# A change to a kernel

A Trainium2 kernel in raw Bass. Each change is traced through the code before it is run; then its result is given, and at the end why.

## The inputs

From the reference program:

~~~python
kernel_name = 'mk_macaron_d1_jaxref_r8_b32a26'
_drawn_inputs = setup_inputs
def setup_inputs(seed: int=0):
    np.random.seed(seed)
    _w = jnp.asarray
    def _L0_attn_setup():
        import jax, jax.numpy as jnp
        import numpy as np
        D_MODEL = 256
        N_HEADS = 16
        HEAD_DIM = D_MODEL // N_HEADS
        ROPE_THETA = 10000.0
        BATCH = 2
        SEQ_LEN = 256
        def _apply_rope(x):
            S = x.shape[2]
            inv_freq = 1.0 / ROPE_THETA ** (jnp.arange(0, HEAD_DIM, 2, dtype=jnp.float32) / HEAD_DIM)
            t = jnp.arange(S, dtype=jnp.float32)
            freqs = jnp.outer(t, inv_freq)
            cos = jnp.cos(freqs)
            sin = jnp.sin(freqs)
            x1 = x[..., 0::2]
            x2 = x[..., 1::2]
            rot = jnp.stack([x1 * cos - x2 * sin, x1 * sin + x2 * cos], axis=-1)
            return rot.reshape(x.shape)
        key = jax.random.key(seed)
        ks = jax.random.split(key, 5)
        scale = 1.0 / np.sqrt(D_MODEL)
        x = jax.random.normal(ks[0], (BATCH, SEQ_LEN, D_MODEL), dtype=jnp.float32)
        Wq = jax.random.normal(ks[1], (D_MODEL, D_MODEL), dtype=jnp.float32) * scale
        Wk = jax.random.normal(ks[2], (D_MODEL, D_MODEL), dtype=jnp.float32) * scale
        Wv = jax.random.normal(ks[3], (D_MODEL, D_MODEL), dtype=jnp.float32) * scale
        Wo = jax.random.normal(ks[4], (D_MODEL, D_MODEL), dtype=jnp.float32) * scale
        return {'x': x, 'Wq': Wq, 'Wk': Wk, 'Wv': Wv, 'Wo': Wo}
    _L0_attn_in = _L0_attn_setup()
    def _L0_ffn_setup():
        import jax, jax.numpy as jnp
        import numpy as np
        EPS = 1e-08
        def _bit_quant(w):
            scale = jnp.maximum(jnp.mean(jnp.abs(w)), EPS)
            w_ternary = jnp.clip(jnp.round(w / scale), -1.0, 1.0)
            return w + jax.lax.stop_gradient(w_ternary - w)
        key = jax.random.key(seed)
        k = jax.random.split(key, 5)
        emb, dff = (256, 1024)
        B, S = (4, 256)
        x = jax.random.normal(k[0], (B, S, emb), dtype=jnp.float32)
        w1 = jax.random.normal(k[1], (dff, emb), dtype=jnp.float32) * 0.02
        b1 = jax.random.normal(k[2], (dff,), dtype=jnp.float32) * 0.02
        w2 = jax.random.normal(k[3], (emb, dff), dtype=jnp.float32) * 0.02
        b2 = jax.random.normal(k[4], (emb,), dtype=jnp.float32) * 0.02
        return {'x': x, 'w1': w1, 'b1': b1, 'w2': w2, 'b2': b2}
    _L0_ffn_in = _L0_ffn_setup()
    _d = {'L0_attn_x': _L0_attn_in['x'], 'L0_attn_Wq': _L0_attn_in['Wq'], 'L0_attn_Wk': _L0_attn_in['Wk'], 'L0_attn_Wv': _L0_attn_in['Wv'], 'L0_attn_Wo': _L0_attn_in['Wo'], 'L0_ffn_w1': _L0_ffn_in['w1'], 'L0_ffn_b1': _L0_ffn_in['b1'], 'L0_ffn_w2': _L0_ffn_in['w2'], 'L0_ffn_b2': _L0_ffn_in['b2']}
    _x0 = _d['L0_attn_x']
    _d['L0_attn_x'] = jax.random.normal(jax.random.fold_in(jax.random.key(seed), 1), (16, 256, 256), dtype=_x0.dtype)
    del _x0
    return _d
def setup_inputs(seed=0):
    import zlib
    import numpy as np
    out = dict(_drawn_inputs(seed))
    spreads = {}
    factors = {'L0_attn_Wq': 8.0,
     'L0_attn_Wk': 8.0,
     'L0_attn_Wv': 8.0,
     'L0_attn_Wo': 8.0,
     'L0_ffn_b1': 8.0,
     'L0_ffn_b2': 200.0}
    for name, (base, spread) in spreads.items():
        noise = np.random.default_rng([zlib.crc32(name.encode()), seed]).standard_normal(out[name].shape)
        drawn = base * np.exp(spread * noise) if base else spread * noise
        out[name] = jnp.asarray(drawn.astype(out[name].dtype))
    for name, factor in factors.items():
        out[name] = (out[name] * factor).astype(out[name].dtype)
    return out
~~~

## The kernel

This version passes the check below. Parts that the changes do not touch are left out, as marked.

~~~python
import concourse.bass as bass
from concourse import mybir
from contextlib import ExitStack
import numpy as np
F32 = mybir.dt.float32
F32R = mybir.dt.float32r
BF16 = mybir.dt.bfloat16
ALU = mybir.AluOpType
ACT = mybir.ActivationFunctionType
AX = mybir.AxisListType
P = 128
BATCH, SEQ, D, F, HEADS = 16, 256, 256, 1024, 16
HD = D // HEADS
KC = D // P
FC = F // P
TILES = BATCH * SEQ // P
CT = 4
CHUNKS = TILES // CT
LAST = CHUNKS - 1
CN = CT * P
QT = SEQ // P
GROUPS = HEADS // 4
BY_ACT = (0, 2, 4)
BY_DVE = (1, 3, 5, 6, 7)
LN_EPS = 1e-5
QUANT_EPS = 1e-8
MASKED = -1e30
PARTS = 3
SPLIT = 6 * HD
ROWS = SPLIT + PARTS
def macaron_kernel(nc, x, w1t, b1, w2t, b2, wqk, wv, wo, rope_cos, rope_sin, out):
    ctx = ExitStack()
    with ctx:
        def sb(name, shape, dt=F32):
            return ctx.enter_context(nc.sbuf_tensor(name, shape, dt))
        def bank(name):
            return ctx.enter_context(nc.psum_tensor(name, [P, 512], F32))
        def sem(name):
            return ctx.enter_context(nc.semaphore(name))
        banks = [bank(f"bank{i}") for i in range(8)]
        scratch = nc.dram_tensor("qk_parts", (BATCH, PARTS, 2, 2, HD // 2, HEADS, SEQ), BF16, kind="Internal").ap()
        res = sb("res", [P, TILES, D])
        w1q = sb("w1q", [P, KC, F], F32R)
        w2q = sb("w2q", [P, FC, D], F32R)
        b1c = sb("b1c", [P, FC])
        b2h = sb("b2h", [P, D])
        wqk_hi, wqk_lo = sb("wqk_hi", [P, KC, 2 * D], F32R), sb("wqk_lo", [P, KC, 2 * D], F32R)
        wv_hi, wv_lo = sb("wv_hi", [P, KC, D], F32R), sb("wv_lo", [P, KC, D], F32R)
        wo_hi, wo_lo = sb("wo_hi", [P, KC, D], F32R), sb("wo_lo", [P, KC, D], F32R)
        cos_t = sb("cos_t", [P, SEQ])
        sin_t = sb("sin_t", [P, 2, SEQ])
        ident = sb("ident", [P, P])
        ident_b = sb("ident_b", [P, P], BF16)
        mask_qk = sb("mask_qk", [P, 4, P], BF16)
        mask_kq = sb("mask_kq", [P, 4, P], BF16)
        ones_mean = sb("ones_mean", [P, P])
        ones_rows = sb("ones_rows", [PARTS, SEQ], BF16)
        pad_cols = sb("pad_cols", [P, HD])
        stats = sb("stats", [P, CT, 6])
        both = sb("both", [P, CT, 2])
        apart = sb("apart", [P, CT])
        variance = sb("variance", [P, CT])
        mean = sb("mean", [P, CT])
        minus_half = sb("minus_half", [P, CT])
        rstd = sb("rstd", [P, CT])
        xn = sb("xn", [P, CT, D])
        xt_hi, xt_lo = sb("xt_hi", [P, KC, CN], F32R), sb("xt_lo", [P, KC, CN], F32R)
        wsum = sb("wsum", [P, 32])
        wsum2 = sb("wsum2", [P, 4])
        wtot = sb("wtot", [P, 2])
        thr = sb("thr", [P, 2, 2])
        w1_in, w2_in = [sem(f"w1_in{k}") for k in range(KC)], sem("w2_in")
        bias_in, attw_in, x_in = sem("bias_in"), sem("attw_in"), sem("x_in")
        const_ready, b2_ready = sem("const_ready"), sem("b2_ready")
        s_fold, s_fold2, s_tot, s_mean, s_thr, s_low1, s_low, s_quant = (sem(n) for n in (
            "w1_fold", "w2_fold", "w_tot", "w_mean", "w_thr", "w1_low", "w2_low", "w_quant"))
        s_whi, s_wlo = sem("s_whi"), sem("s_wlo")
        ln_stat, ln_mom, ln_rstd, xn_ready = (sem(n) for n in (
            "ln_stat", "ln_mom", "ln_rstd", "xn_ready"))
        xt_ps, xt_hi_s, xt_lo_s = sem("xt_ps"), sem("xt_hi_s"), sem("xt_lo_s")
# ... lines 81 to 98 left out
        def moments(pool, n):
            pool.wait_ge(ln_stat, CT * n + CT)
            normaliser(pool, ln_mom, ln_rstd, n, CT)
# ... lines 102 to 109 left out
        def transpose_x(pe, n):
            pe.wait_ge(xn_ready, CT * n + CT)
            pe.wait_ge(xt_lo_s, KC * n)
            for k in range(KC):
                for t in range(CT):
                    last = nc.tensor.transpose(banks[k][:, t * P:(t + 1) * P], xn[:, t, k * P:(k + 1) * P], ident[:])
                last.then_inc(xt_ps, 1)
        def round_xt(act, n):
            for k in range(KC):
                act.wait_ge(xt_ps, KC * n + k + 1)
                nc.scalar.copy(xt_hi[:, k, :], banks[k][:]).then_inc(xt_hi_s, 1)
# ... lines 121 to 139 left out
        def feed_forward(phase):
# ... lines 141 to 143 left out
            with nc.sbuf_tensor(f"g{phase}", [P, FC, CN], F32) as g, \
                    nc.sbuf_tensor(f"g_hi{phase}", [P, FC, CN], F32R) as g_hi, \
                    nc.sbuf_tensor(f"g_lo{phase}", [P, FC, CN], F32R) as g_lo, ExitStack() as staging:
                if phase == 0:
                    def st(name, shape):
                        return staging.enter_context(nc.sbuf_tensor(name, shape, F32))
                    w1f, w2f, b2f = st("w1f", [P, KC, F]), st("w2f", [P, FC, D]), st("b2f", [P, D])
                    wqk_f, wv_f, wo_f = st("wqk_f", [P, KC, 2 * D]), st("wv_f", [P, KC, D]), st("wo_f", [P, KC, D])
                    raw = [w1f[:].rearrange("p c f -> p (c f)"), w2f[:].rearrange("p c f -> p (c f)")]
                    tern = [w1q[:].rearrange("p c f -> p (c f)"), w2q[:].rearrange("p c f -> p (c f)")]
                    att_weights = ((wqk_hi, wqk_lo, wqk_f, wqk), (wv_hi, wv_lo, wv_f, wv), (wo_hi, wo_lo, wo_f, wo))
                block = staging.enter_context(nc.Block())
                def threshold(m):
                    nc.vector.wait_ge(s_mean, m + 1)
                    nc.vector.tensor_scalar(thr[:, m, 0:1], y_bank[m][:, 0:1], QUANT_EPS, 0.5, ALU.max, ALU.mult).then_inc(s_thr, 1)
                    nc.vector.wait_ge(s_thr, 2 * m + 1)
                    nc.vector.tensor_scalar(thr[:, m, 1:2], thr[:, m, 0:1], -1.0, None, ALU.mult).then_inc(s_thr, 1)
                @block.sync
                def _(sp):
                    if phase == 0:
                        def load_x(c):
                            sp.dma_start(res[:, bass.ts(c, CT), :], x[bass.ts(c, CN), :].rearrange("(t p) d -> p t d", p=P))\
                              .then_inc(x_in, 16)
                        load_x(0)
                        for k in range(2):
                            sp.dma_start(w1f[:, k, :], w1t[k * P:(k + 1) * P, :]).then_inc(w1_in[k], 16)
                        w2v = w2t.rearrange("(c p) f -> p c f", p=P)
                        for k in range(2):
                            sp.dma_start(w2f[:, 4 * k:4 * k + 4, :], w2v[:, 4 * k:4 * k + 4, :]).then_inc(w2_in, 16)
                        for _, _, full, src in att_weights:
                            sp.dma_start(full[:], src.rearrange("(c p) f -> p c f", p=P)).then_inc(attw_in, 16)
                        sp.dma_start(cos_t[:], rope_cos).then_inc(attw_in, 16)
                        sp.dma_start(sin_t[:], rope_sin).then_inc(attw_in, 16)
                        with sp.Fori(1, CHUNKS) as c:
                            sp.wait_ge(x_in, 16 * c)
                            load_x(c)
                        sp.wait_ge(attw_in, 80)
                    else:
                        with sp.Fori(0, CHUNKS) as c:
                            sp.wait_ge(y_done, CT * (base + c) + CT + 2)
                            sp.dma_start(out[bass.ts(c, CN), :].rearrange("(t p) d -> p t d", p=P), res[:, bass.ts(c, CT), :])\
                              .then_inc(out_s, 16)
                        sp.wait_ge(out_s, 16 * CHUNKS)
                @block.gpsimd
                def _(pool):
                    if phase == 0:
                        constants(pool)
                        moments(pool, 0)
                        pool.wait_ge(bias_in, 32)
                        pool.tensor_scalar(b2h[:], b2f[:], 0.5, None, ALU.mult).then_inc(b2_ready, 1)
                        pool.wait_ge(s_thr, 4)
                        for k in range(4):
                            pool.tensor_scalar(tern[1][:, k * 512:(k + 1) * 512], raw[1][:, k * 512:(k + 1) * 512],
                                               thr[:, 1, 1:2], None, ALU.is_lt).then_inc(s_low, 1)
                        pool.wait_ge(b2_ready, 1)
                    def residual(c):
                        pool.wait_ge(xn_ready, CT * (norm + c) + CT)
                        pool.tensor_tensor(res[:, bass.ts(c, CT), :], res[:, bass.ts(c, CT), :],
                                           b2h[:].unsqueeze(1).broadcast_to([P, CT, D]), ALU.add).then_inc(xb_ready, 1)
                    residual(0)
                    with pool.Fori(1, CHUNKS) as c:
                        moments(pool, c + norm)
                        residual(c)
                    if phase == 0:
                        moments(pool, CHUNKS)
                        for n, (hi, lo, full, _) in enumerate(att_weights):
                            pool.wait_ge(s_whi, n + 1)
                            pool.tensor_tensor(lo[:], full[:], hi[:].bitcast(F32), ALU.subtract).then_inc(s_wlo, 1)
                        pool.wait_ge(s_wlo, len(att_weights))
                @block.vector
                def _(dve):
                    if phase == 0:
# ... lines 216 to 252 left out
                    def chunk(c, following):
                        gc, n = c + base, c + norm + 1
                        first = phase == 0 and isinstance(c, int) and c == 0
                        if following is not None:
                            if phase == 0 and (first or not isinstance(c, int)):
                                dve.wait_ge(x_in, 16 * c + 32)
                            ln_stats(following)
                        for f in range(FC):
                            if f in BY_DVE:
                                dve.wait_ge(g_ready, 4 + FC * gc + f + 1)
                                nc.vector.tensor_copy(g_hi[:, f, :], g[:, f, :]).then_inc(ghi_s, 1)
                            if f > 0:
                                if first and f % 2 == 1:
                                    ternary_w2(f // 2)
                                low_part(gc, f - 1)
                        low_part(gc, FC - 1)
                        if following is not None:
                            ln_apply(dve, following, n)
                        dve.wait_ge(xb_ready, gc + 1)
                        for t in range(CT):
                            if t == 2 and following is not None:
                                split_xt(dve, n)
                            dve.wait_ge(y_ready, CT * gc + t + 1)
                            nc.vector.scalar_tensor_tensor(res[:, CT * c + t, :], y_bank[t % 2][:, 0:D], 0.5,
                                                           res[:, CT * c + t, :], ALU.mult, ALU.add).then_inc(y_done, 1)
# ... lines 278 to 284 left out
                def _(act):
                    act.preload_act_table(ACT.Gelu)
                    if phase == 0:
                        act.sem_inc(g_ready, 4)
                        with nc.allow_non_contiguous_dma(reason="b1 is 4 KiB in all"):
                            act.dma_start(b1c[:], b1.rearrange("(c p) -> p c", p=P)).then_inc(bias_in, 16)
                        act.dma_start(b2f[:], b2.partition_broadcast(P)).then_inc(bias_in, 16)
                    def chunk(c, more):
                        gc = c + base
                        for f in range(FC):
                            act.wait_ge(h_ready, FC * gc + f + 1)
                            nc.scalar.activation(g[:, f, :], h_bank[f % 4][:], ACT.Gelu, bias=b1c[:, f:f + 1]).then_inc(g_ready, 1)
                            if f - 1 in BY_ACT:
                                act.wait_ge(g_ready, 4 + FC * gc + f)
                                nc.scalar.copy(g_hi[:, f - 1, :], g[:, f - 1, :]).then_inc(ghi_act, 1)
                        if more:
                            round_xt(act, c + norm + 1)
                    if phase == 0:
                        act.wait_ge(w2_in, 32)
                        for k in range(4):
                            nc.scalar.activation(g[:, k, :], raw[1][:, k * 512:(k + 1) * 512], ACT.Abs,
                                                 accum_out=wsum2[:, k:k + 1]).then_inc(s_fold2, 1)
                        round_xt(act, 0)
                        act.wait_ge(attw_in, 80)
                        for hi, _, full, _ in att_weights:
                            nc.scalar.copy(hi[:], full[:]).then_inc(s_whi, 1)
                        act.wait_ge(bias_in, 32)
                        act.wait_ge(s_fold2, 4)
                    with act.Fori(0, LAST) as c:
                        chunk(c, True)
                    chunk(LAST, phase == 0)
                @block.tensor
                def _(pe):
                    def chunk(c, more):
                        gc = c + base
                        n = c + norm
                        first = phase == 0 and isinstance(c, int) and c == 0
                        pe.wait_ge(xt_hi_s, KC * n + KC)
                        pe.wait_ge(xt_lo_s, KC * n + KC)
                        for f in range(FC):
                            if f == FC // 2 and first:
                                pe.wait_ge(s_quant, 2)
                            pe.wait_ge(g_ready, FC * gc + f + 1)
                            for i, (k, part) in enumerate((k, part) for part in (xt_hi, xt_lo) for k in range(KC)):
                                last = nc.tensor.matmul(h_bank[f % 4][:], w1q[:, k, f * P:(f + 1) * P], part[:, k, :],
                                                        start=i == 0, stop=i == 2 * KC - 1)
                            last.then_inc(h_ready, 1)
                        for t in range(CT):
                            if t == 2 and more:
                                transpose_x(pe, n + 1)
                            if t == 0 and first:
                                pe.wait_ge(s_quant, 3)
                            pe.wait_ge(y_done, CT * gc + t + 1)
                            for f in range(FC):
                                if t == 0 and first:
                                    pe.wait_ge(s_quant, 3 + f // 2)
                                if t == 0:
                                    pe.wait_ge(glo_s, FC * gc + f + 1)
                                for part in (g_hi, g_lo):
                                    last = nc.tensor.matmul(y_bank[t % 2][:, 0:D], part[:, f, t * P:(t + 1) * P], w2q[:, f, :],
                                                            start=f == 0 and part is g_hi, stop=f == FC - 1 and part is g_lo)
                            last.then_inc(y_ready, 1)
                    if phase == 0:
                        pe.wait_ge(const_ready, 13)
                        for m in range(2):
                            pe.wait_ge(s_tot, m + 1)
                            nc.tensor.matmul(y_bank[m][:, 0:1], ones_mean[:], wtot[:, m:m + 1], start=True, stop=True)\
                              .then_inc(s_mean, 1)
                            if m == 0:
                                transpose_x(pe, 0)
                        pe.wait_ge(s_quant, 1)
                        chunk(0, True)
                    with pe.Fori(1 - phase, LAST) as c:
                        chunk(c, True)
                    chunk(LAST, phase == 0)
        feed_forward(0)
        with nc.sbuf_tensor("v_all", [P, TILES, D], F32) as v_all, ExitStack() as heads:
            q6, k6 = ([heads.enter_context(nc.sbuf_tensor(f"{n}6_{p}", [ROWS, HEADS, SEQ], BF16)) for p in range(2)] for n in "qk")
            v_pad = [heads.enter_context(nc.sbuf_tensor(f"v_pad{p}", [P, QT, HEADS, 32], F32)) for p in range(2)]
            loaded = [[sem(f"att_loaded{p}{h}") for h in range(2)] for p in range(2)]
            before = project(nc, heads, sem, banks, scratch, res, v_all, wqk_hi, wqk_lo, wv_hi, wv_lo, cos_t, sin_t, ident, ident_b,
                    stats, normaliser, mean, rstd, xn, xt_hi, xt_lo, q6, k6, v_pad, loaded, pad_cols, ones_rows)
            attend(nc, before, sem, banks, scratch, res, v_all, wo_hi, wo_lo, ident, ident_b, mask_qk, mask_kq, q6, k6, v_pad, loaded,
                   CHUNKS + 1, moments, ln_stats, ln_apply, transpose_x, round_xt, split_xt)
        feed_forward(1)
Q_RUNS = ((0, 0, 2), (2, 0, 3), (5, 0, 1))
K_RUNS = ((0, 0, 3), (3, 0, 1), (4, 0, 2))
LOADS = 16 * (len(Q_RUNS) + len(K_RUNS))
def load_heads(sp, scratch, q6, k6, loaded, at, par, half):
    heads = slice(8 * half, 8 * half + 8)
    for buf, qk, runs in ((q6, 0, Q_RUNS), (k6, 1, K_RUNS)):
        for slot, part, n in runs:
            sp.dma_start(buf[par][slot * HD:(slot + n) * HD, heads, :].rearrange("r h s -> r (h s)"),
                         scratch[at, part:part + n, qk, :, :, heads, :].rearrange("a e d h s -> (a e d) (h s)")
                         if n == 1 else scratch[at, part:part + n, qk, :, :, heads, :].rearrange("a e d h s -> a (e d) (h s)"))\
              .then_inc(loaded[par][half], 16)
def project(nc, ctx, sem, banks, scratch, res, v_all, wqk_hi, wqk_lo, wv_hi, wv_lo, cos_t, sin_t, ident, ident_b,
            stats, normaliser, mean, rstd, xn, xt_hi, xt_lo, q6, k6, v_pad, loaded, pad_cols, ones_rows):
    (stat_s, mom_s, rstd_s, xn_s, xt_ps, hi_s, lo_s, qk_ready, v_ready, rope_s, rot_s, top_s,
     rest_s, mid_s, low_s, v_done, ones_in) = (sem("qkv_" + n) for n in (
        "stat", "mom", "rstd", "xn", "xt_ps", "hi", "lo", "qk_ready", "v_ready", "rope", "rot", "top",
        "rest", "mid", "low", "v_done", "ones_in"))
    stored = [sem(f"qkv_stored{p}") for p in range(2)]
    xt_bank, qk_bank, v_bank = banks[0], (banks[1:3], banks[3:5]), banks[5:7]
    PAIRS = BATCH // 2
# ... lines 390 to 397 left out
    def known(b, least, most):
        return not isinstance(b, int) or least <= b <= most
    def four(name):
        return ctx.enter_context(nc.sbuf_tensor(name, [P, 2, 2 * SEQ], F32))
    by_cos, by_sin, rot, rest = four("by_cos"), four("by_sin"), four("rot"), [four(f"rest{p}") for p in range(2)]
    parts = [ctx.enter_context(nc.sbuf_tensor(f"parts{p}", [P, PARTS, 2, 2 * SEQ], BF16)) for p in range(2)]
    xt = [(xt_hi[:, :, k * SEQ:(k + 1) * SEQ], xt_lo[:, :, k * SEQ:(k + 1) * SEQ]) for k in range(2)]
    xt_view = xt_bank[:].rearrange("p (k n) -> p k n", k=KC)
    def project_vector(dve):
        def statistics(pair):
            for t in range(CT):
                nc.vector.bn_stats(stats[:, t, :], res[:, CT * pair + t, :]).then_inc(stat_s, 1)
        def normalise(b, par, pair):
            dve.wait_ge(rstd_s, 2 * pair)
            for t in range(QT):
                n = QT * par + t
                nc.vector.tensor_scalar(xn[:, n, :], res[:, QT * b + t, :], mean[:, n:n + 1], rstd[:, n:n + 1],
                                        ALU.subtract, ALU.mult).then_inc(xn_s, 1)
        def low_xt(b, par):
            dve.wait_ge(hi_s, b - 1)
            nc.vector.tensor_tensor(xt[par][1], xt_view, xt[par][0].bitcast(F32), ALU.subtract).then_inc(lo_s, 1)
        def take_rest(b, par):
            for t in range(2):
                dve.wait_ge(top_s, 2 * b + t + 1)
                nc.vector.tensor_tensor(rest[par][:, t, :], rot[:, t, :], parts[par][:, 0, t, :], ALU.subtract).then_inc(rest_s, 1)
        def rotate(b, par):
            for t in range(2):
                dve.wait_ge(qk_ready, 2 * b + t + 1)
                q = qk_bank[par][t][:].rearrange("p (e s) -> p e s", e=2)
                nc.vector.tensor_tensor(by_cos[:, t, :].rearrange("p (e s) -> p e s", e=2), q,
                                        cos_t[:].unsqueeze(1).broadcast_to([P, 2, SEQ]), ALU.mult)
                for e in range(2):
                    last = nc.vector.tensor_tensor(by_sin[:, t, e * SEQ:(e + 1) * SEQ], q[:, 1 - e, :], sin_t[:, e, :], ALU.mult)
                last.then_inc(rope_s, 1)
        def body(b, par, pair):
            if known(b, 1, BATCH):
                take_rest(b - 1, 1 - par)
            if known(b, 1, BATCH - 2):
                low_xt(b + 1, 1 - par)
            rotate(b, par)
            if isinstance(b, int) and b == 0:
                normalise(2, 0, 1)
            if known(b, 0, BATCH - 4):
                normalise(b + 3, 1 - par, pair + 1 + par)
            if par == 0 and known(b, 0, BATCH - 6):
                statistics(pair + 2)
        statistics(1)
        steady(dve, body)
        take_rest(BATCH - 1, 1)
    def project_gpsimd(pool):
        def moments(pair):
            pool.wait_ge(stat_s, CT * pair)
            normaliser(pool, mom_s, rstd_s, pair - 1, CT)
# ... lines 451 to 454 left out
        def body(b, par, pair):
            for t in range(2):
                pool.wait_ge(rope_s, 2 * b + t + 1)
                pool.tensor_tensor(rot[:, t, :], by_cos[:, t, :], by_sin[:, t, :], ALU.add).then_inc(rot_s, 1)
            if known(b, 1, BATCH):
                low(b - 1, 1 - par)
            if par == 0 and known(b, 0, BATCH - 6):
                moments(pair + 2)
# ... lines 463 to 465 left out
    def project_scalar(act):
        def round_xt(b, par):
            act.wait_ge(xt_ps, b - 1)
            nc.scalar.copy(xt[par][0], xt_view).then_inc(hi_s, 1)
        def middle(b, par):
            for t in range(2):
                act.wait_ge(rest_s, 2 * b + t + 1)
                nc.scalar.copy(parts[par][:, 1, t, :], rest[par][:, t, :]).then_inc(mid_s, 1)
        def body(b, par, pair):
            if known(b, 1, BATCH - 2):
                round_xt(b + 1, 1 - par)
            if known(b, 1, BATCH):
                middle(b - 1, 1 - par)
            act.wait_ge(v_ready, b + 1)
            nc.scalar.copy(v_all[:, bass.ts(b, QT), :].rearrange("p t d -> p (t d)"), v_bank[par][:]).then_inc(v_done, 1)
            if known(b, 2, BATCH):
                act.wait_ge(stored[par], 16 * pair)
            for t in range(2):
                act.wait_ge(rot_s, 2 * b + t + 1)
                nc.scalar.copy(parts[par][:, 0, t, :], rot[:, t, :]).then_inc(top_s, 1)
# ... lines 486 to 490 left out
    def project_tensor(pe):
        def transpose_x(b, par):
            pe.wait_ge(xn_s, QT * (b - 1))
            if known(b, 3, BATCH):
                pe.wait_ge(lo_s, b - 2)
            for k in range(KC):
                for t in range(QT):
                    last = nc.tensor.transpose(xt_bank[:, k * SEQ + t * P:k * SEQ + (t + 1) * P],
                                               xn[:, QT * par + t, k * P:(k + 1) * P], ident[:])
            last.then_inc(xt_ps, 1)
        passes = [(k, a, w) for a, w in ((0, 0), (0, 1), (1, 0)) for k in range(KC)]
        def body(b, par, pair):
            if known(b, 2, BATCH - 2):
                transpose_x(b + 1, 1 - par)
            if known(b, 2, BATCH):
                pe.wait_ge(hi_s, b - 1)
                pe.wait_ge(lo_s, b - 1)
            for t in range(2):
                if known(b, 2, BATCH):
                    pe.wait_ge(rope_s, 2 * (b - 2) + t + 1)
                for e in range(2):
                    for n, (k, a, w) in enumerate(passes):
                        last = nc.tensor.matmul(qk_bank[par][t][:, e * SEQ:(e + 1) * SEQ],
                                                (wqk_hi, wqk_lo)[w][:, k, (2 * t + e) * P:(2 * t + e + 1) * P],
                                                xt[par][a][:, k, :], start=n == 0, stop=n == len(passes) - 1)
                last.then_inc(qk_ready, 1)
            if known(b, 2, BATCH):
                pe.wait_ge(v_done, b - 1)
            for t in range(QT):
                for n, (k, a, w) in enumerate(passes):
                    last = nc.tensor.matmul(v_bank[par][:, t * D:(t + 1) * D], xt[par][a][:, k, t * P:(t + 1) * P],
                                            (wv_hi, wv_lo)[w][:, k, :], start=n == 0, stop=n == len(passes) - 1)
            last.then_inc(v_ready, 1)
            if isinstance(b, int) and b == 1:
                transpose_x(2, 0)
# ... lines 526 to 536 left out
        for par in range(2):
# ... lines 538 to 544 left out
        for par in range(2):
            sp.wait_ge(stored[par], 16 * PAIRS)
    return (project_sync, project_gpsimd, project_vector, project_scalar, project_tensor), by_cos, by_sin, rope_s, v_done
def attend(nc, before, sem, banks, scratch, res, v_all, wo_hi, wo_lo, ident, ident_b, mask_qk, mask_kq, q6, k6, v_pad, loaded,
           following, moments, ln_stats, ln_apply, transpose_x, round_xt, split_xt):
    U = 3 * GROUPS
    HALF = HEADS // 2
    s_ring, t_ring, o_bank, turn_bank, out_bank = banks[0:2], banks[2:4], banks[4:6], banks[6], banks[7]
    (s_ready, s_done, max_s, t_ready, t_done, pv_done, o_copied, turned, normed, att_ps, att_hi_s, att_lo_s,
     wo_ready, wo_done, mt_ps, mt_sb, vp_ready, den_s, zeroed) = (sem("att_" + n) for n in (
        "s_ready", "s_done", "max", "t_ready", "t_done", "pv_done", "o_copied", "turned", "normed", "att_ps", "att_hi",
        "att_lo", "wo_ready", "wo_done", "mt_ps", "mt_sb", "vp_ready", "den", "zeroed"))
    (project_sync, project_gpsimd, project_vector, project_scalar, project_tensor), by_cos, by_sin, rope_s, v_done = before
    m_loaded = [[sem(f"att_m_loaded{p}{h}") for h in range(2)] for p in range(2)]
    with ExitStack() as ctx:
        def sb(name, shape, dt=F32):
            return ctx.enter_context(nc.sbuf_tensor(name, shape, dt))
        probs = [sb(f"probs{p}", [P, 4 * SEQ + 4 * P]) for p in range(2)]
        rden = sb("rden", [P, QT, 4])
        att = by_cos[:, 0, :].rearrange("p (t d) -> p t d", t=QT)
        o_sb = [by_sin[:, p, 0:SEQ] for p in range(2)]
        att_hi, att_lo = sb("att_hi_t", [P, KC, SEQ], F32R), sb("att_lo_t", [P, KC, SEQ], F32R)
        mx = sb("mx", [P, 2, QT, HALF])
        neg, neg_rest = sb("neg", [P, QT, HALF]), sb("neg_rest", [P, QT, HALF])
        m_parts = sb("m_parts", [P, QT, P // HALF, HALF], BF16)
# ... lines 570 to 624 left out
        def _(sp):
            def T(b, g, u):
                if u == 2 and g % 2 == 1 and b.refill:
                    sp.wait_ge(t_ready, U * b.at + 3 * g + 3)
                    load_heads(sp, scratch, q6, k6, loaded, b.at + 2, b.par, g // 2)
            def MT(b, half):
                sp.wait_ge(mt_sb, 2 * b.at + half + 1)
                for j in range(PARTS):
                    sp.dma_start(q6[b.par][SPLIT + j:SPLIT + j + 1, HALF * half:HALF * half + HALF, :],
                                 mt[half][j * HALF:(j + 1) * HALF, :]).then_inc(m_loaded[b.par][half], 16)
            project_sync(sp)
            schedule(nothing, T, nothing, MT, nothing, nothing, nothing, nothing, nothing, sp.Fori)
# ... lines 637 to 662 left out
            def NEXT(g):
                if g == 0:
                    moments(pool, following)
# ... lines 666 to 672 left out
        def _(dve):
# ... lines 674 to 685 left out
            def OT(b, g):
# ... lines 687 to 692 left out
                nc.vector.tensor_tensor(att[:, :, 4 * HD * g:4 * HD * (g + 1)].rearrange("p t (j e) -> p t j e", j=4),
                                        o[:, :, :, 0:HD], rden[:].unsqueeze(3).broadcast_to([P, QT, 4, HD]), ALU.mult)\
                  .then_inc(normed, 1)
            def ANT(b):
                dve.wait_ge(att_hi_s, b.at + 1)
                nc.vector.tensor_tensor(att_lo[:].rearrange("p k s -> p (k s)"), out_bank[:],
                                        att_hi[:].rearrange("p k s -> p (k s)").bitcast(F32), ALU.subtract).then_inc(att_lo_s, 1)
            def WO(b):
                dve.wait_ge(wo_ready, b.at + 1)
                nc.vector.tensor_tensor(res[:, bass.ts(b.at, QT), :], out_bank[:].rearrange("p (t d) -> p t d", t=QT),
                                        res[:, bass.ts(b.at, QT), :], ALU.add).then_inc(wo_done, 1)
            def NEXT(g):
                if g == 0:
                    dve.wait_ge(wo_done, 2)
                    ln_stats(0)
                if g == 1:
                    ln_apply(dve, 0, following)
                if g == 3:
                    split_xt(dve, following)
            project_vector(dve)
            schedule(S, nothing, nothing, nothing, nothing, OT, ANT, WO, NEXT, dve.Fori)
            dve.wait_ge(wo_done, BATCH)
        @block.scalar
        def _(act):
            def T(b, g, u):
                if u == 0 and (b.second or g >= 2):
                    act.wait_ge(pv_done, GROUPS * b.at + g - 1)
                act.wait_ge(t_ready, U * b.at + 3 * g + u + 1)
                nc.scalar.activation(probs[g % 2][:, 512 * u:512 * u + 512], t_ring[(3 * g + u) % 2][:], ACT.Exp, scale=0.25)\
                  .then_inc(t_done, 1)
            def PV(b, g):
                act.wait_ge(pv_done, GROUPS * b.at + g + 1)
                if b.second or g >= 2:
                    act.wait_ge(turned, GROUPS * b.at + g - 1)
                nc.scalar.copy(o_sb[g % 2], o_bank[g % 2][:, 0:SEQ]).then_inc(o_copied, 1)
            def MT(b, half):
                act.wait_ge(mt_ps, 2 * b.at + half + 1)
                if b.second:
                    act.wait_ge(m_loaded[1 - b.par][half], 48 * b.before)
                nc.scalar.copy(mt[half][:], turn_bank[0:PARTS * HALF, 0:SEQ // 2].bitcast(BF16)).then_inc(mt_sb, 1)
            def ANT(b):
                act.wait_ge(att_ps, b.at + 1)
                nc.scalar.copy(att_hi[:].rearrange("p k s -> p (k s)"), out_bank[:]).then_inc(att_hi_s, 1)
            def NEXT(g):
                if g == 3:
                    round_xt(act, following)
            project_scalar(act)
            act.preload_act_table(ACT.Exp)
            schedule(nothing, T, nothing, MT, PV, nothing, ANT, nothing, NEXT, act.Fori)
        @block.tensor
        def _(pe):
# ... lines 744 to 826 left out
            def ANT(b):
                pe.wait_ge(normed, GROUPS * b.at + GROUPS)
                if b.second:
                    pe.wait_ge(wo_done, b.at)
                for k in range(KC):
                    for t in range(QT):
                        last = nc.tensor.transpose(out_bank[:, k * SEQ + t * P:k * SEQ + (t + 1) * P],
                                                   att[:, t, k * P:(k + 1) * P], ident[:])
                last.then_inc(att_ps, 1)
            def WO(b):
                pe.wait_ge(att_lo_s, b.at + 1)
                passes = [(k, a, w) for a, w in ((att_hi, wo_hi), (att_hi, wo_lo), (att_lo, wo_hi)) for k in range(KC)]
                for t in range(QT):
                    for n, (k, a, w) in enumerate(passes):
                        last = nc.tensor.matmul(out_bank[:, t * D:(t + 1) * D], a[:, k, t * P:(t + 1) * P], w[:, k, :],
                                                start=n == 0, stop=n == len(passes) - 1)
                last.then_inc(wo_ready, 1)
            def NEXT(g):
                if g == 2:
                    pe.wait_ge(s_done, U * BATCH)
                    transpose_x(pe, following)
# ... lines 848 to 851 left out
    def __init__(self, at, par):
        self.at, self.par = at, par
# ... lines 854 to 858 left out
    def known(self):
        return isinstance(self.at, int)
# ... lines 861 to 867 left out
    last = property(lambda self: self.known and self.at == BATCH - 1)
# ... lines 869 to 871 left out
def kernel(**inputs):
# ... lines 873 to 893 left out
    args = [nc.dram_tensor(n, a.shape, mybir.dt.from_np(a.dtype), kind="ExternalInput").ap() for n, a in arrays.items()]
    out = nc.dram_tensor("out", (BATCH * SEQ, D), F32, kind="ExternalOutput").ap()
# ... lines 896 to 899 left out
~~~

## The check

Each version is built for the chip and then run in the instruction-level simulator with its race detector on. The run must end, and the outputs must be finite and agree with the reference within bounds. A version can fail by a data race, a semaphore race, a deadlock, NaN or inf, wrong values, a read of memory that it has not written, or a refusal by the build. The simulator fills memory that was never written with NaN and refuses most reads of bytes that still belong to an earlier tile. The race detector takes semaphore waits and drains, with what follows from them, as order. Queue order serves between TensorE's matmuls and transposes, except in the row-tile case below; on another engine it does not order a compute instruction's write after an earlier compute instruction's read, whatever the distance. It also counts as data races, when nothing orders them, two engines on one PSUM bank and 32-partition quadrant, reads included; two matmuls from different row tiles of one tiling mode into one bank and quadrant; and two Pool instructions in which different Q7 cores both read or both write the same 16 partitions, the cores being counted from each operand's start partition. A wait on an engine's compute instruction covers its earlier compute instructions. Most reads of SBUF or PSUM bytes last written under another tensor's name are refused, padding included.

## Change 1, to the kernel above

~~~diff
--- before.py
+++ after.py
@@ -44,9 +44,7 @@
         w2q = sb("w2q", [P, FC, D], F32R)
         b1c = sb("b1c", [P, FC])
         b2h = sb("b2h", [P, D])
-        wqk_hi, wqk_lo = sb("wqk_hi", [P, KC, 2 * D], F32R), sb("wqk_lo", [P, KC, 2 * D], F32R)
-        wv_hi, wv_lo = sb("wv_hi", [P, KC, D], F32R), sb("wv_lo", [P, KC, D], F32R)
-        wo_hi, wo_lo = sb("wo_hi", [P, KC, D], F32R), sb("wo_lo", [P, KC, D], F32R)
+        wqk_f, wv_f, wo_f = sb("wqk_f", [P, KC, 2 * D]), sb("wv_f", [P, KC, D]), sb("wo_f", [P, KC, D])
         cos_t = sb("cos_t", [P, SEQ])
         sin_t = sb("sin_t", [P, 2, SEQ])
         ident = sb("ident", [P, P])
@@ -65,6 +63,7 @@
         rstd = sb("rstd", [P, CT])
         xn = sb("xn", [P, CT, D])
         xt_hi, xt_lo = sb("xt_hi", [P, KC, CN], F32R), sb("xt_lo", [P, KC, CN], F32R)
+        xt_full = sb("xt_full", [P, KC, CN])
         wsum = sb("wsum", [P, 32])
         wsum2 = sb("wsum2", [P, 4])
         wtot = sb("wtot", [P, 2])
@@ -74,7 +73,6 @@
         const_ready, b2_ready = sem("const_ready"), sem("b2_ready")
         s_fold, s_fold2, s_tot, s_mean, s_thr, s_low1, s_low, s_quant = (sem(n) for n in (
             "w1_fold", "w2_fold", "w_tot", "w_mean", "w_thr", "w1_low", "w2_low", "w_quant"))
-        s_whi, s_wlo = sem("s_whi"), sem("s_wlo")
         ln_stat, ln_mom, ln_rstd, xn_ready = (sem(n) for n in (
             "ln_stat", "ln_mom", "ln_rstd", "xn_ready"))
         xt_ps, xt_hi_s, xt_lo_s = sem("xt_ps"), sem("xt_hi_s"), sem("xt_lo_s")
@@ -148,10 +146,9 @@
                     def st(name, shape):
                         return staging.enter_context(nc.sbuf_tensor(name, shape, F32))
                     w1f, w2f, b2f = st("w1f", [P, KC, F]), st("w2f", [P, FC, D]), st("b2f", [P, D])
-                    wqk_f, wv_f, wo_f = st("wqk_f", [P, KC, 2 * D]), st("wv_f", [P, KC, D]), st("wo_f", [P, KC, D])
                     raw = [w1f[:].rearrange("p c f -> p (c f)"), w2f[:].rearrange("p c f -> p (c f)")]
                     tern = [w1q[:].rearrange("p c f -> p (c f)"), w2q[:].rearrange("p c f -> p (c f)")]
-                    att_weights = ((wqk_hi, wqk_lo, wqk_f, wqk), (wv_hi, wv_lo, wv_f, wv), (wo_hi, wo_lo, wo_f, wo))
+                    att_weights = ((wqk_f, wqk), (wv_f, wv), (wo_f, wo))
                 block = staging.enter_context(nc.Block())
                 def threshold(m):
                     nc.vector.wait_ge(s_mean, m + 1)
@@ -170,7 +167,7 @@
                         w2v = w2t.rearrange("(c p) f -> p c f", p=P)
                         for k in range(2):
                             sp.dma_start(w2f[:, 4 * k:4 * k + 4, :], w2v[:, 4 * k:4 * k + 4, :]).then_inc(w2_in, 16)
-                        for _, _, full, src in att_weights:
+                        for full, src in att_weights:
                             sp.dma_start(full[:], src.rearrange("(c p) f -> p c f", p=P)).then_inc(attw_in, 16)
                         sp.dma_start(cos_t[:], rope_cos).then_inc(attw_in, 16)
                         sp.dma_start(sin_t[:], rope_sin).then_inc(attw_in, 16)
@@ -206,10 +203,6 @@
                         residual(c)
                     if phase == 0:
                         moments(pool, CHUNKS)
-                        for n, (hi, lo, full, _) in enumerate(att_weights):
-                            pool.wait_ge(s_whi, n + 1)
-                            pool.tensor_tensor(lo[:], full[:], hi[:].bitcast(F32), ALU.subtract).then_inc(s_wlo, 1)
-                        pool.wait_ge(s_wlo, len(att_weights))
                 @block.vector
                 def _(dve):
                     if phase == 0:
@@ -305,14 +298,15 @@
                             nc.scalar.activation(g[:, k, :], raw[1][:, k * 512:(k + 1) * 512], ACT.Abs,
                                                  accum_out=wsum2[:, k:k + 1]).then_inc(s_fold2, 1)
                         round_xt(act, 0)
-                        act.wait_ge(attw_in, 80)
-                        for hi, _, full, _ in att_weights:
-                            nc.scalar.copy(hi[:], full[:]).then_inc(s_whi, 1)
                         act.wait_ge(bias_in, 32)
                         act.wait_ge(s_fold2, 4)
                     with act.Fori(0, LAST) as c:
                         chunk(c, True)
                     chunk(LAST, phase == 0)
+                    if phase == 0:
+                        act.wait_ge(xt_lo_s, KC * (CHUNKS + 1))
+                        for k in range(KC):
+                            nc.scalar.copy(xt_full[:, k, :], banks[k][:])
                 @block.tensor
                 def _(pe):
                     def chunk(c, more):
@@ -362,9 +356,9 @@
             q6, k6 = ([heads.enter_context(nc.sbuf_tensor(f"{n}6_{p}", [ROWS, HEADS, SEQ], BF16)) for p in range(2)] for n in "qk")
             v_pad = [heads.enter_context(nc.sbuf_tensor(f"v_pad{p}", [P, QT, HEADS, 32], F32)) for p in range(2)]
             loaded = [[sem(f"att_loaded{p}{h}") for h in range(2)] for p in range(2)]
-            before = project(nc, heads, sem, banks, scratch, res, v_all, wqk_hi, wqk_lo, wv_hi, wv_lo, cos_t, sin_t, ident, ident_b,
-                    stats, normaliser, mean, rstd, xn, xt_hi, xt_lo, q6, k6, v_pad, loaded, pad_cols, ones_rows)
-            attend(nc, before, sem, banks, scratch, res, v_all, wo_hi, wo_lo, ident, ident_b, mask_qk, mask_kq, q6, k6, v_pad, loaded,
+            before = project(nc, heads, sem, banks, scratch, res, v_all, wqk_f, wv_f, cos_t, sin_t, ident, ident_b,
+                    stats, normaliser, mean, rstd, xn, xt_full, q6, k6, v_pad, loaded, pad_cols, ones_rows)
+            attend(nc, before, sem, banks, scratch, res, v_all, wo_f, ident, ident_b, mask_qk, mask_kq, q6, k6, v_pad, loaded,
                    CHUNKS + 1, moments, ln_stats, ln_apply, transpose_x, round_xt, split_xt)
         feed_forward(1)
 Q_RUNS = ((0, 0, 2), (2, 0, 3), (5, 0, 1))
@@ -378,11 +372,11 @@
                          scratch[at, part:part + n, qk, :, :, heads, :].rearrange("a e d h s -> (a e d) (h s)")
                          if n == 1 else scratch[at, part:part + n, qk, :, :, heads, :].rearrange("a e d h s -> a (e d) (h s)"))\
               .then_inc(loaded[par][half], 16)
-def project(nc, ctx, sem, banks, scratch, res, v_all, wqk_hi, wqk_lo, wv_hi, wv_lo, cos_t, sin_t, ident, ident_b,
-            stats, normaliser, mean, rstd, xn, xt_hi, xt_lo, q6, k6, v_pad, loaded, pad_cols, ones_rows):
-    (stat_s, mom_s, rstd_s, xn_s, xt_ps, hi_s, lo_s, qk_ready, v_ready, rope_s, rot_s, top_s,
+def project(nc, ctx, sem, banks, scratch, res, v_all, wqk_f, wv_f, cos_t, sin_t, ident, ident_b,
+            stats, normaliser, mean, rstd, xn, xt_full, q6, k6, v_pad, loaded, pad_cols, ones_rows):
+    (stat_s, mom_s, rstd_s, xn_s, xt_ps, hi_s, qk_ready, v_ready, rope_s, rot_s, top_s,
      rest_s, mid_s, low_s, v_done, ones_in) = (sem("qkv_" + n) for n in (
-        "stat", "mom", "rstd", "xn", "xt_ps", "hi", "lo", "qk_ready", "v_ready", "rope", "rot", "top",
+        "stat", "mom", "rstd", "xn", "xt_ps", "hi", "qk_ready", "v_ready", "rope", "rot", "top",
         "rest", "mid", "low", "v_done", "ones_in"))
     stored = [sem(f"qkv_stored{p}") for p in range(2)]
     xt_bank, qk_bank, v_bank = banks[0], (banks[1:3], banks[3:5]), banks[5:7]
@@ -401,7 +395,7 @@
         return ctx.enter_context(nc.sbuf_tensor(name, [P, 2, 2 * SEQ], F32))
     by_cos, by_sin, rot, rest = four("by_cos"), four("by_sin"), four("rot"), [four(f"rest{p}") for p in range(2)]
     parts = [ctx.enter_context(nc.sbuf_tensor(f"parts{p}", [P, PARTS, 2, 2 * SEQ], BF16)) for p in range(2)]
-    xt = [(xt_hi[:, :, k * SEQ:(k + 1) * SEQ], xt_lo[:, :, k * SEQ:(k + 1) * SEQ]) for k in range(2)]
+    xt = [xt_full[:, :, k * SEQ:(k + 1) * SEQ] for k in range(2)]
     xt_view = xt_bank[:].rearrange("p (k n) -> p k n", k=KC)
     def project_vector(dve):
         def statistics(pair):
@@ -413,9 +407,6 @@
                 n = QT * par + t
                 nc.vector.tensor_scalar(xn[:, n, :], res[:, QT * b + t, :], mean[:, n:n + 1], rstd[:, n:n + 1],
                                         ALU.subtract, ALU.mult).then_inc(xn_s, 1)
-        def low_xt(b, par):
-            dve.wait_ge(hi_s, b - 1)
-            nc.vector.tensor_tensor(xt[par][1], xt_view, xt[par][0].bitcast(F32), ALU.subtract).then_inc(lo_s, 1)
         def take_rest(b, par):
             for t in range(2):
                 dve.wait_ge(top_s, 2 * b + t + 1)
@@ -432,12 +423,12 @@
         def body(b, par, pair):
             if known(b, 1, BATCH):
                 take_rest(b - 1, 1 - par)
-            if known(b, 1, BATCH - 2):
-                low_xt(b + 1, 1 - par)
             rotate(b, par)
             if isinstance(b, int) and b == 0:
                 normalise(2, 0, 1)
             if known(b, 0, BATCH - 4):
+                if known(b, 1, BATCH):
+                    dve.wait_ge(hi_s, b)
                 normalise(b + 3, 1 - par, pair + 1 + par)
             if par == 0 and known(b, 0, BATCH - 6):
                 statistics(pair + 2)
@@ -466,7 +457,7 @@
     def project_scalar(act):
         def round_xt(b, par):
             act.wait_ge(xt_ps, b - 1)
-            nc.scalar.copy(xt[par][0], xt_view).then_inc(hi_s, 1)
+            nc.scalar.copy(xt[par], xt_view).then_inc(hi_s, 1)
         def middle(b, par):
             for t in range(2):
                 act.wait_ge(rest_s, 2 * b + t + 1)
@@ -492,34 +483,32 @@
         def transpose_x(b, par):
             pe.wait_ge(xn_s, QT * (b - 1))
             if known(b, 3, BATCH):
-                pe.wait_ge(lo_s, b - 2)
+                pe.wait_ge(hi_s, b - 2)
             for k in range(KC):
                 for t in range(QT):
                     last = nc.tensor.transpose(xt_bank[:, k * SEQ + t * P:k * SEQ + (t + 1) * P],
                                                xn[:, QT * par + t, k * P:(k + 1) * P], ident[:])
             last.then_inc(xt_ps, 1)
-        passes = [(k, a, w) for a, w in ((0, 0), (0, 1), (1, 0)) for k in range(KC)]
         def body(b, par, pair):
             if known(b, 2, BATCH - 2):
                 transpose_x(b + 1, 1 - par)
             if known(b, 2, BATCH):
                 pe.wait_ge(hi_s, b - 1)
-                pe.wait_ge(lo_s, b - 1)
             for t in range(2):
                 if known(b, 2, BATCH):
                     pe.wait_ge(rope_s, 2 * (b - 2) + t + 1)
                 for e in range(2):
-                    for n, (k, a, w) in enumerate(passes):
+                    for k in range(KC):
                         last = nc.tensor.matmul(qk_bank[par][t][:, e * SEQ:(e + 1) * SEQ],
-                                                (wqk_hi, wqk_lo)[w][:, k, (2 * t + e) * P:(2 * t + e + 1) * P],
-                                                xt[par][a][:, k, :], start=n == 0, stop=n == len(passes) - 1)
+                                                wqk_f[:, k, (2 * t + e) * P:(2 * t + e + 1) * P],
+                                                xt[par][:, k, :], start=k == 0, stop=k == KC - 1)
                 last.then_inc(qk_ready, 1)
             if known(b, 2, BATCH):
                 pe.wait_ge(v_done, b - 1)
             for t in range(QT):
-                for n, (k, a, w) in enumerate(passes):
-                    last = nc.tensor.matmul(v_bank[par][:, t * D:(t + 1) * D], xt[par][a][:, k, t * P:(t + 1) * P],
-                                            (wv_hi, wv_lo)[w][:, k, :], start=n == 0, stop=n == len(passes) - 1)
+                for k in range(KC):
+                    last = nc.tensor.matmul(v_bank[par][:, t * D:(t + 1) * D], xt[par][:, k, t * P:(t + 1) * P],
+                                            wv_f[:, k, :], start=k == 0, stop=k == KC - 1)
             last.then_inc(v_ready, 1)
             if isinstance(b, int) and b == 1:
                 transpose_x(2, 0)
@@ -545,15 +534,15 @@
         for par in range(2):
             sp.wait_ge(stored[par], 16 * PAIRS)
     return (project_sync, project_gpsimd, project_vector, project_scalar, project_tensor), by_cos, by_sin, rope_s, v_done
-def attend(nc, before, sem, banks, scratch, res, v_all, wo_hi, wo_lo, ident, ident_b, mask_qk, mask_kq, q6, k6, v_pad, loaded,
+def attend(nc, before, sem, banks, scratch, res, v_all, wo_f, ident, ident_b, mask_qk, mask_kq, q6, k6, v_pad, loaded,
            following, moments, ln_stats, ln_apply, transpose_x, round_xt, split_xt):
     U = 3 * GROUPS
     HALF = HEADS // 2
     s_ring, t_ring, o_bank, turn_bank, out_bank = banks[0:2], banks[2:4], banks[4:6], banks[6], banks[7]
-    (s_ready, s_done, max_s, t_ready, t_done, pv_done, o_copied, turned, normed, att_ps, att_hi_s, att_lo_s,
+    (s_ready, s_done, max_s, t_ready, t_done, pv_done, o_copied, turned, normed, att_ps, att_copied,
      wo_ready, wo_done, mt_ps, mt_sb, vp_ready, den_s, zeroed) = (sem("att_" + n) for n in (
-        "s_ready", "s_done", "max", "t_ready", "t_done", "pv_done", "o_copied", "turned", "normed", "att_ps", "att_hi",
-        "att_lo", "wo_ready", "wo_done", "mt_ps", "mt_sb", "vp_ready", "den", "zeroed"))
+        "s_ready", "s_done", "max", "t_ready", "t_done", "pv_done", "o_copied", "turned", "normed", "att_ps", "att_copied",
+        "wo_ready", "wo_done", "mt_ps", "mt_sb", "vp_ready", "den", "zeroed"))
     (project_sync, project_gpsimd, project_vector, project_scalar, project_tensor), by_cos, by_sin, rope_s, v_done = before
     m_loaded = [[sem(f"att_m_loaded{p}{h}") for h in range(2)] for p in range(2)]
     with ExitStack() as ctx:
@@ -563,7 +552,7 @@
         rden = sb("rden", [P, QT, 4])
         att = by_cos[:, 0, :].rearrange("p (t d) -> p t d", t=QT)
         o_sb = [by_sin[:, p, 0:SEQ] for p in range(2)]
-        att_hi, att_lo = sb("att_hi_t", [P, KC, SEQ], F32R), sb("att_lo_t", [P, KC, SEQ], F32R)
+        att_t = sb("att_t", [P, KC, SEQ])
         mx = sb("mx", [P, 2, QT, HALF])
         neg, neg_rest = sb("neg", [P, QT, HALF]), sb("neg_rest", [P, QT, HALF])
         m_parts = sb("m_parts", [P, QT, P // HALF, HALF], BF16)
@@ -693,10 +682,6 @@
                 nc.vector.tensor_tensor(att[:, :, 4 * HD * g:4 * HD * (g + 1)].rearrange("p t (j e) -> p t j e", j=4),
                                         o[:, :, :, 0:HD], rden[:].unsqueeze(3).broadcast_to([P, QT, 4, HD]), ALU.mult)\
                   .then_inc(normed, 1)
-            def ANT(b):
-                dve.wait_ge(att_hi_s, b.at + 1)
-                nc.vector.tensor_tensor(att_lo[:].rearrange("p k s -> p (k s)"), out_bank[:],
-                                        att_hi[:].rearrange("p k s -> p (k s)").bitcast(F32), ALU.subtract).then_inc(att_lo_s, 1)
             def WO(b):
                 dve.wait_ge(wo_ready, b.at + 1)
                 nc.vector.tensor_tensor(res[:, bass.ts(b.at, QT), :], out_bank[:].rearrange("p (t d) -> p t d", t=QT),
@@ -710,7 +695,7 @@
                 if g == 3:
                     split_xt(dve, following)
             project_vector(dve)
-            schedule(S, nothing, nothing, nothing, nothing, OT, ANT, WO, NEXT, dve.Fori)
+            schedule(S, nothing, nothing, nothing, nothing, OT, nothing, WO, NEXT, dve.Fori)
             dve.wait_ge(wo_done, BATCH)
         @block.scalar
         def _(act):
@@ -732,7 +717,7 @@
                 nc.scalar.copy(mt[half][:], turn_bank[0:PARTS * HALF, 0:SEQ // 2].bitcast(BF16)).then_inc(mt_sb, 1)
             def ANT(b):
                 act.wait_ge(att_ps, b.at + 1)
-                nc.scalar.copy(att_hi[:].rearrange("p k s -> p (k s)"), out_bank[:]).then_inc(att_hi_s, 1)
+                nc.scalar.copy(att_t[:].rearrange("p k s -> p (k s)"), out_bank[:]).then_inc(att_copied, 1)
             def NEXT(g):
                 if g == 3:
                     round_xt(act, following)
@@ -834,12 +819,11 @@
                                                    att[:, t, k * P:(k + 1) * P], ident[:])
                 last.then_inc(att_ps, 1)
             def WO(b):
-                pe.wait_ge(att_lo_s, b.at + 1)
-                passes = [(k, a, w) for a, w in ((att_hi, wo_hi), (att_hi, wo_lo), (att_lo, wo_hi)) for k in range(KC)]
+                pe.wait_ge(att_copied, b.at + 1)
                 for t in range(QT):
-                    for n, (k, a, w) in enumerate(passes):
-                        last = nc.tensor.matmul(out_bank[:, t * D:(t + 1) * D], a[:, k, t * P:(t + 1) * P], w[:, k, :],
-                                                start=n == 0, stop=n == len(passes) - 1)
+                    for k in range(KC):
+                        last = nc.tensor.matmul(out_bank[:, t * D:(t + 1) * D], att_t[:, k, t * P:(t + 1) * P], wo_f[:, k, :],
+                                                start=k == 0, stop=k == KC - 1)
                 last.then_inc(wo_ready, 1)
             def NEXT(g):
                 if g == 2:
~~~

### Trace

1. The diff in order.
   - Setup: six F32R weight tensors become persistent F32 `wqk_f, wv_f, wo_f`. `xt_full` [P, 2, 512] is added. `s_whi` and `s_wlo` go.
   - Feed-forward phase 0: the staging copies and the Pool subtractions with their final wait go. The ACT rounding loop and its `attw_in` wait go. ACT gains a wait on `xt_lo_s` and two copies from `banks[0..1]` to `xt_full`.
   - `project`: signature changes; `lo_s` and `low_xt` go; DVE gains `dve.wait_ge(hi_s, b)`; PE waits on `hi_s` and runs two fp32 passes instead of six.
   - `attend`: `att_hi`/`att_lo` become `att_t`, two semaphores become `att_copied`, DVE's `ANT` goes, and `WO` uses two passes.

2. Names and space. The project tuple has 16 targets and 16 strings. The attend tuple has 18 and 18. Weights held 4096+4096+2048+2048+2048+2048 = 16384 bytes per partition; now 8192, plus 4096 for `xt_full`. Phase 0 also loses 8192 of staging, and `att_t` saves 2048. Space shrinks in every phase.

3. Operands. `wqk_f[:, k, 128 columns]` and `xt[par][:, k, :]` are both F32 in SBUF. Output is 256 fp32 columns, within a bank. `start=k == 0` clears bits over the whole bank, but the other half's group is closed by then and its data stays, as the Trainium skill's PSUM page states. `att_t` with `wo_f` has the same form. ACT copies PSUM to SBUF in F32, which is legal.

4. Who writes the weights before PE reads them? SP loads five tensors into `attw_in`, 5 x 16 = 80, and still ends with `sp.wait_ge(attw_in, 80)`. PE reads them only in the next block. `cos_t` already travels by this SP wait and the block end to DVE's `rotate`. The weights follow that same path.

5. New ACT copies. CHUNKS = 8, so the wait is for 2 x 9 = 18. Chunk n = 0 gives 2, and the last, n = 8, gives 18. `transpose_x` waits `KC * n`, which confirms KC increments per n; `split_xt` itself is left out. At 18, DVE has finished with both banks, so no ACT/DVE collision on banks 0 and 1. Could it hang? DVE calls `split_xt` at t == 2 of the last chunk; that needs PE's transpose and ACT's `round_xt`, both before the new wait. No cycle.

6. Contents of the copy. `banks[k]` holds four tiles, 512 tokens. `xt[0]` takes 0:256 (batch 0) and `xt[1]` takes 256:512 (batch 1), matching the batches PE reads without a `hi_s` wait. Both k planes are written.

7. The copies carry no increment. Does anything order them before PE's first project matmul, which reads `xt_full` and writes `banks[1]`? PE at b = 0 has no wait. Only the end of the phase 0 block separates them. The kernel treats that end as a barrier, since DVE reads `cos_t` in project after only SP's wait. Whether it also drains ACT is not shown in the printed lines. An all-engine barrier is described as a drain plus wait on each engine, which would close this. The removed Pool `s_wlo` wait could have been caution or necessity. This stays the main residual risk.

8. Project's hi chain. `round_xt(b+1)` waits `xt_ps >= b` and raises `hi_s` to b. For b = 1: `transpose_x(2, 0)` at the end of PE body 1 gives `xt_ps` 1, ACT makes `hi_s` 1, and PE body 2 waits `hi_s >= 1`. For b = 8: PE waits 7, the count for batch 8. For b = 15: it waits 14, the last, from ACT body 14. All values are reached.

9. `xt_bank` reuse. `transpose_x(3)` waits `hi_s >= 1`, ACT's copy of batch 2. `transpose_x(15)` waits 13, the copy of batch 14. ACT is now the only reader. Overwriting `xt[1-par]` for batch b+1 follows `xt_ps`, whose transposes sit after the matmuls of b-1 on PE, and MATMULs complete in program order.

10. `xn` reuse. `low_xt(b+1)` used to wait `hi_s >= b` before `normalise(b+3)` overwrote the slots. The new line waits for the same value: b = 1 waits 1, so batch 2's transposes are done before batch 4 lands in slots 0 and 1. b = 12 waits 12, batch 13 before batch 15. At b = 0 the earlier readers are in phase 0. For b = 13 and 14 there is no normalise. The later `ln_apply` follows `rotate(15)`, whose `qk_ready` wait covers all the earlier PE transposes.

11. Other orders carried by `low_xt`. Is `rest[1-par]` still free when `take_rest(b-1)` writes it? It waits `top_s` of b-1; ACT's tops in body b-1 follow `middle(b-2)`, thus `middle(b-3)` too. They also waited `rot_s` from Pool body b-1, after Pool's low of b-3. `by_cos` reuse follows the same `top_s` to `rot_s` chain. `qk_bank` retains its `rope_s` wait and `v_bank` its `v_done` wait. These close.

12. Attend's `out_bank`. PE transposes, ACT copies and raises `att_copied` to b+1, and PE's `WO` waits for b+1 before overwriting. DVE reads after `wo_ready`, and the next `ANT` waits `wo_done >= b.at`. `att_t` is overwritten only after `att_ps` of the next batch, later on PE than `WO`.

13. DVE's removed `ANT` also held back `OT(b+1, 0)`, which writes `att` while PE may still transpose batch b. `WO(b)` on DVE waits `wo_ready`, which covers the transposes, if it comes before that `OT`. `schedule` is left out, as are the waits at the start of `OT`. `turned` counts turns per group; if PE turns b+1 after its `ANT(b)`, that wait also covers it. The old DVE order required `ANT(b)` before `OT(b+1, 0)`, and PE runs the same `schedule`, so that path gives cover. No printed line opens a race.

14. Values. Full fp32 products replace a three-term split of the same operands, so accuracy does not drop.

15. Weighing. No certain fault emerges. The riskiest access is the uncounted write of `xt_full` against PE's first read, closed by the block end if it drains ACT. Second is `att` reuse, closed by PE order. The forecast is a pass, with a data race as the alternative.

Verdict before the run: it passes the check (chance of passing: 80 in 100).

### Result

The version passed the check. It also gave the right result on a Trainium2 chip.

## Why change 1 passed

A near version failed with a data race:

~~~text
PsumBankConflict: PSUM bank conflict (core 0): DVE READ(bank0) and the earlier Activation READ(bank0) both use PSUM bank 0, partitions 0-31, and nothing orders them: the earlier instruction is Activation instruction #113 and engine DVE is only synchronized with Activation instructions through #111.
Prior Instruction I-608 : ACT TensorCopy out=[dt.float32@xt_full_set:[[1024, 128], [1, 512]]] in=[dt.float32@bank0_set:[[512, 128], [1, 512]]] 
Current Instruction I-496 : DVE TensorTensor wait:S[xt_hi_s]>=17 out=[dt.float32r@xt_lo_set:[[1024, 128], [1, 512]]] in=[dt.float32@bank0_set:[[512, 128], [1, 512]], dt.float32@xt_hi_set:[[1024, 128], [1, 512]]] op=AluOpType.subtract  update:S[xt_lo_s]++1
~~~

From that version to this one:

~~~diff
--- before.py
+++ after.py
@@ -305,4 +305,5 @@
                     chunk(LAST, phase == 0)
                     if phase == 0:
+                        act.wait_ge(xt_lo_s, KC * (CHUNKS + 1))
                         for k in range(KC):
                             nc.scalar.copy(xt_full[:, k, :], banks[k][:])
@@ -427,4 +428,6 @@
                 normalise(2, 0, 1)
             if known(b, 0, BATCH - 4):
+                if known(b, 1, BATCH):
+                    dve.wait_ge(hi_s, b)
                 normalise(b + 3, 1 - par, pair + 1 + par)
             if par == 0 and known(b, 0, BATCH - 6):
~~~

The easiest break is in phase 0's tail. ACT now reads `banks[k]` a second time with `nc.scalar.copy(xt_full[:, k, :], banks[k][:])`, while DVE's low-part subtraction reads the same banks. `act.wait_ge(xt_lo_s, KC * (CHUNKS + 1))` asks for 2 x 9 = 18, the last low part's increment, so both DVE reads are finished.

The near version lacked that line. Its message names ACT I-608 writing `xt_full` from bank 0 and DVE I-496, waiting `xt_hi_s` >= 17, reading bank 0 and raising `xt_lo_s`. 17 is 2 x 8 + 1: chunk n = 8, k = 0. DVE was synchronised with ACT only through #111; the copy is #113. Two reads conflict: the check's text says so, and the PSUM skill page gives a hardware error for ScalarE-read with VectorE-read in one bank and quadrant. The old kernel had no second ACT read there.

The near version also lacked `dve.wait_ge(hi_s, b)`. Removing `low_xt` removed a wait that kept `normalise(b + 3, ...)` from overwriting `xn` slots before PE had transposed batch b + 1. By the printed code it is needed at b = 1, where PE runs `transpose_x(2, 0)` after the matmuls that `rotate(1)` waits for; from b = 2 on, `transpose_x(b + 1, ...)` comes first in PE's body, so `rotate(b)`'s `qk_ready` wait covers it too. The message does not report this second fault, and its failure alone is not run. Here `hi_s` >= b follows `xt_ps` >= b, which covers those transposes. `att_copied` replaces `att_lo_s` before `WO` reuses `out_bank`.

The trace in hindsight. Step 5 decided it, naming the ACT/DVE pair on banks 0 and 1 and the 18 that orders them; step 10 closed the other restored wait. Recounted: 16384 bytes of old weights against 8192 plus 4096; 16 and 18 names; `hi_s` 12 before batch 15 is normalised.

Step 7 rests on how a block ends, which is not printed, and the final weighing calls it the riskiest access, without listing the bank read that the near version actually broke. The pass settles for the checker that this handover is ordered. Step 13 rests on the left-out `schedule` and the start of `OT`; the pass shows no race there. Step 5 infers `split_xt` from its counts, and the message confirms its read of bank 0.

To carry over. When a change adds a second ScalarE read of a PSUM bank, check that it waits for VectorE's read of that bank, and when a VectorE step is deleted, check which later overwrite its wait protected.
